# A change to a kernel

A Trainium2 kernel in raw Bass. Each change is traced through the code before it is run; then its result is given, and at the end why.

## The inputs

From the reference program:

~~~python
kernel_name = 'mk_gnn_ffn_d1_gnn_r32_2652e0'
~~~

The reference program's inputs, by name, type and shape:

~~~text
x: float32 [50000, 256]
src: int32 [50000]
dst: int32 [50000]
L0_gnn_W1: float32 [256, 256]
L0_gnn_b1: float32 [256]
L0_gnn_W2: float32 [256, 256]
L0_gnn_b2: float32 [256]
L0_ffn_sW1: float32 [256, 256]
L0_ffn_sb1: float32 [256]
L0_ffn_sW2: float32 [256, 128]
L0_ffn_sb2: float32 [128]
L0_ffn_sW3: float32 [128, 256]
L0_ffn_sb3: float32 [256]
L0_ffn_eW1: float32 [4, 256, 128]
L0_ffn_eb1: float32 [4, 128]
L0_ffn_eW2: float32 [4, 128, 64]
L0_ffn_eb2: float32 [4, 64]
L0_ffn_eW3: float32 [4, 64, 256]
L0_ffn_eb3: float32 [4, 256]
L0_ffn_gW: float32 [256, 4]
L0_ffn_gb: float32 [4]
~~~

## The kernel

This version passes the check below. Parts that the changes do not touch are left out, as marked.

~~~python
from contextlib import ExitStack
import numpy as np
import concourse.bass as bass
from concourse import mybir
F32, F32R, F16, I32 = mybir.dt.float32, mybir.dt.float32r, mybir.dt.float16, mybir.dt.int32
ALU = mybir.AluOpType
ACT = mybir.ActivationFunctionType
AX = mybir.AxisListType
P = 128
N = 50000
E = 50000
D = 256
FT = D // P
GN = 500
NG = N // GN
SP_ = 125
NS = GN // SP_
EQ = 5
CAP = EQ * P
NT = NG * EQ
EP = 125
EC = E // EP
CB = 5
BK = 5
STR = BK * CB
# ... lines 26 to 31 stand in the diff
NEG_UP = 2 ** 15 - HALF_SRC
NX = 4
H1T = 6
H2T = 3
NB3 = 14
NF1 = 4
L1_BANKS = (0, 1, 4, 5, 0, 1)
# ... lines 39 to 45 stand in the diff
        def sb(name, shape, dt, c=ctx):
            return c.enter_context(nc.sbuf_tensor(name, shape, dt))
        bank = [ctx.enter_context(nc.psum_tensor(f"bank{b}", [P, 512], F32)) for b in range(8)]
        ident_sb = sb("ident_sb", [P, P], F32)
        iota_sb = sb("iota_sb", [P, GN], F32)
        bias12 = sb("bias12", [P, NS, D], F32)
        bl1_sb = sb("bl1_sb", [P, H1T], F32)
        bl2_sb = sb("bl2_sb", [P, H2T], F32)
        gb_sb = sb("gb_sb", [P, NX], F32)
        tie_sb = sb("tie_sb", [P, NX, NX], F32)
        half_neg = sb("half_neg", [P, EQ], F32)
        ones_r = sb("ones_r", [P, 8], F32R)
        zeros_r = sb("zeros_r", [P, 8], F32R)
        w1_hl = sb("w1_hl", [P, 2, FT, D], F32R)
        w2_hl = sb("w2_hl", [P, 2, FT, D], F32R)
        wl1_hl = sb("wl1_hl", [P, 2, FT, H1T * P], F32R)
        wl2_hl = sb("wl2_hl", [P, 2, 6, P], F32R)
        wl3_hl = sb("wl3_hl", [P, 2, H2T, D], F32R)
        gw_hl = sb("gw_hl", [P, 2, FT, 8], F32R)
        b3_r = sb("b3_r", [NB3, D], F32R)
        selg_r = sb("selg_r", [NB3, 2, P], F32R)
        src_of_slot = sb("src_of_slot", [P, NT], I32)
        col_of_slot = sb("col_of_slot", [P, NT], F32)
        rounds_sb = sb("rounds_sb", [1, 1], I32)
        s_passed = sem("lone_waits_passed")
        def wait_alone(eng, on, value):
            eng.wait_ge(on, value)
            if not isinstance(value, int):
                eng.sem_inc(s_passed, 1)
        s_w = sem("weights_loaded")
        s_cst = sem("constants_loaded")
        s_edge_in = sem("edges_loaded")
        s_bs = sem("bias_ready")
        with ExitStack() as c0:
            stage = {}
            parts = (("w1", w1t, w1_hl, 1), ("w2", w2t, w2_hl, 1), ("wl1", wl1, wl1_hl, 1),
                     ("wl2", wl2, wl2_hl, 1), ("wl3", wl3, wl3_hl, 1))
            for nm, ap, hl, _ in parts:
                stage[nm] = sb("st_" + nm, [P, *hl.shape[2:]], F32, c0)
            st_gw = sb("st_gw", [P, FT, NX], F32, c0)
            st_b3 = sb("st_b3", [NB3, D], F32, c0)
            st_b3b = sb("st_b3b", [NB3, D], F32, c0)
            st_sel = sb("st_sel", [NB3, 3, P], F32, c0)
            st_b = sb("st_b", [P, 2, D], F32, c0)
            b3_hi = sb("b3_hi", [NB3, D], F32R, c0)
            b3_lo = sb("b3_lo", [NB3, D], F32, c0)
            s_hi = sem("weight_high_ready")
            s_lo = sem("weight_low_ready")
            with nc.Block() as block:
                @block.sync
                def _(sp):
                    for nm, ap, _, _ in parts:
                        sp.dma_start(stage[nm][:], ap).then_inc(s_w, 16)
                    sp.dma_start(st_gw[:], gw).then_inc(s_w, 16)
                    sp.dma_start(st_b3[:], b3).then_inc(s_w, 16)
                    sp.dma_start(st_sel[:], selg).then_inc(s_w, 16)
                    sp.dma_start(st_b[:], b12.partition_broadcast(P)).then_inc(s_w, 16)
                    sp.dma_start(ident_sb[:], ident).then_inc(s_cst, 16)
                    sp.dma_start(iota_sb[:], iota).then_inc(s_cst, 16)
                    sp.dma_start(bl1_sb[:], bl1).then_inc(s_cst, 16)
                    sp.dma_start(bl2_sb[:], bl2).then_inc(s_cst, 16)
                    sp.dma_start(gb_sb[:], gb.partition_broadcast(P)).then_inc(s_cst, 16)
                    sp.dma_start(tie_sb[:], tie).then_inc(s_cst, 16)
                @block.vector
                def _(dve):
                    dve.wait_ge(s_w, 16 * 9)
                    n = 0
                    for nm, _, hl, _ in parts:
                        dve.tensor_copy(hl[:, 0], stage[nm][:]).then_inc(s_hi, 1)
                        n += 1
                        dve.wait_ge(s_hi, n)
                        dve.tensor_tensor(hl[:, 1], stage[nm][:], hl[:, 0].bitcast(F32),
                                          ALU.subtract).then_inc(s_lo, 1)
                    dve.tensor_copy(gw_hl[:, 0, :, 0:NX], st_gw[:]).then_inc(s_hi, 1)
                    dve.tensor_copy(gw_hl[:, 1, :, 0:NX], st_gw[:]).then_inc(s_hi, 1)
                    dve.memset(gw_hl[:, 1, :, NX:8].bitcast(F32), 0.0).then_inc(s_lo, 1)
                    dve.wait_ge(s_hi, n + 2)
                    dve.tensor_tensor(gw_hl[:, 0, :, NX:8], st_gw[:],
                                      gw_hl[:, 0, :, 0:NX].bitcast(F32),
                                      ALU.subtract).then_inc(s_lo, 1)
                    dve.tensor_copy(b3_hi[:], st_b3[:]).then_inc(s_hi, 1)
                    dve.wait_ge(s_hi, n + 3)
                    dve.tensor_tensor(b3_lo[:], st_b3[:], b3_hi[:].bitcast(F32),
                                      ALU.subtract).then_inc(s_hi, 1)
                    dve.wait_ge(s_hi, n + 4)
                    dve.tensor_scalar(st_b3b[:], b3_lo[:], st_sel[:, 2, 1:2], None,
                                      ALU.mult).then_inc(s_hi, 1)
                    dve.wait_ge(s_hi, n + 5)
                    dve.scalar_tensor_tensor(out=b3_r[:], in0=b3_hi[:].bitcast(F32),
                                             scalar=st_sel[:, 2, 0:1], in1=st_b3b[:],
                                             op0=ALU.mult, op1=ALU.add).then_inc(s_lo, 1)
                    dve.tensor_copy(selg_r[:], st_sel[:, 0:2]).then_inc(s_lo, 1)
                    for s in range(NS):
                        dve.tensor_tensor(bias12[:, s], st_b[:, 0], st_b[:, 1],
                                          ALU.add).then_inc(s_bs, 1)
                    dve.memset(half_neg[:], -0.5).then_inc(s_bs, 1)
# ... lines 142 to 151 stand in the diff
            t0 = sb("t0", [EP, EC], F32, c1)
            t1 = sb("t1", [EP, EC], F32, c1)
            t2 = sb("t2", [EP, EC], F32, c1)
            grp = sb("grp", [EP, EC], F32, c1)
            grp16 = sb("grp16", [EP, EC], F16, c1)
            src_pat = sb("src_pat", [EP, EC], I32, c1)
            src_val = sb("src_val", [EP, EC], F32, c1)
            col16 = sb("col16", [EP, EC], F16, c1)
            rank = sb("rank", [EP, EC], F32, c1)
            slot16 = sb("slot16", [EP, EC], F16, c1)
            tcol = sb("tcol", [EP, EC], F32, c1)
            tmax = sb("tmax", [1, 4], F32, c1)
# ... lines 164 to 180 stand in the diff
            s_rank = sem("ranks_ready")
            def dve_steps(dve):
                count = [0]
                def step(ins):
                    ins.then_inc(s_c, 1)
                    count[0] += 1
                    dve.wait_ge(s_c, count[0])
                return step
            with nc.Block() as block:
                @block.sync
                def _(sp):
                    sp.dma_start(ei[:, 0], src).then_inc(s_edge_in, 16)
# ... lines 193 to 203 stand in the diff
                    step(dve.tensor_copy(ef[:], ei[:]))
# ... lines 205 to 211 stand in the diff
                            oh[:, a], grp16[:, a].unsqueeze(2).to_broadcast([EP, STR, NG]),
                            io16[0:EP, 0:NG].unsqueeze(1).to_broadcast([EP, STR, NG]),
                            ALU.is_equal).then_inc(s_oh, 1)
                    step(dve.scalar_tensor_tensor(out=t1[:], in0=grp[:], scalar=-float(GN),
                                                  in1=ef[:, 0], op0=ALU.mult, op1=ALU.add))
                    step(dve.tensor_scalar(t0[:], t1[:], 1.0 / NS, -0.375, ALU.mult, ALU.add))
                    step(dve.tensor_scalar(t2[:], t0[:], RND, RND, ALU.add, ALU.subtract))
                    step(dve.scalar_tensor_tensor(out=t0[:], in0=t2[:], scalar=-float(NS),
                                                  in1=t1[:], op0=ALU.mult, op1=ALU.add))
                    step(dve.tensor_scalar(t1[:], t0[:], float(SP_), 1.0, ALU.mult, ALU.add))
                    step(dve.tensor_tensor(col16[:], t1[:], t2[:], ALU.add))
                    step(dve.tensor_scalar(t0[:], ef[:, 1], HALF_SRC - 0.5, float(NEG_UP),
                                           ALU.is_gt, ALU.mult))
                    step(dve.tensor_tensor(t1[:], t0[:], ef[:, 1], ALU.add))
                    step(dve.tensor_scalar(t2[:], t1[:], float(F16_LO), None, ALU.add))
                    step(dve.tensor_copy(src_pat[:], t2[:]))
                    step(dve.tensor_copy(src_val[:], src_pat[:].bitcast(F16)[:, 0:2 * EC:2]))
                    dve.wait_ge(s_base, 1)
                    for s_ in range(STR):
# ... lines 231 to 246 stand in the diff
                            dve.wait_ge(s_prod, it * BK + (BK + b + 1))
                            dve.tensor_reduce(rank[:, bass.ds(it * STR + b * CB, CB)], prod[:, b],
                                              AX.X, ALU.add).then_inc(s_rank, 1)
                        for b in range(BK):
                            dve.wait_ge(s_pre, it * BK + (b + 1))
                            dve.tensor_tensor(
                                prod[:, b],
                                bank[b][0:EP, 0:CB * NG].rearrange("p (c g) -> p c g", c=CB),
                                oh[:, bass.ds(it * STR + b * CB, CB)], ALU.mult)\
                               .then_inc(s_prod, 1)
                            if b:
# ... lines 258 to 264 stand in the diff
                                           ALU.subtract))
                    step(dve.tensor_copy(rounds_sb[:], tmax[:, 2:3]))
                @block.tensor
                def _(pe):
# ... lines 269 to 277 stand in the diff
                    with pe.Fori(0, NIT - 2) as it:
                        pe.wait_ge(s_oh, it + 2)
                        for b in range(BK):
                            totals(it + 1, b, False, False)
# ... lines 282 to 313 stand in the diff
            cols1 = sb("cols1", [EP, UNR, CB, NT], F16, c1)
            tpat = sb("tpat", [P, NT], I32, c1)
            tsrc = sb("tsrc", [P, NT], F32, c1)
            tneg = sb("tneg", [P, NT], F32, c1)
            rank_r = sb("rank_r", [EP, EC], F32, c1)
            class TableSems:
                def __init__(self, tag, ahead):
                    self.ahead = ahead
                    self.step = sem(tag + "table_step")
                    self.row1 = sem(tag + "slot_onehots_ready")
                    self.rowv = sem(tag + "slot_sources_ready")
                    self.rowc = sem(tag + "slot_columns_ready")
                    self.col = sem(tag + "table_onehots_ready")
                    self.added = sem(tag + "table_chunks_added")
                    self.sums = sem(tag + "table_sums_done")
                    self.out = sem(tag + "table_written")
            NB = NTI * UNR
            def table_vector(dve, T, r, rk):
                steps = [0]
                def step(ins):
                    ins.then_inc(T.step, 1)
                    steps[0] += 1
                    if steps[0] < 7:
                        dve.wait_ge(T.step, r * 7 + steps[0])
                    else:
                        wait_alone(dve, T.step, r * 7 + 7)
                step(dve.tensor_scalar(t0[:], rk[:], 1.0 / P, -0.498, ALU.mult, ALU.add))
                step(dve.tensor_scalar(t1[:], t0[:], RND, RND, ALU.add, ALU.subtract))
                step(dve.scalar_tensor_tensor(out=t0[:], in0=t1[:], scalar=-float(P),
                                              in1=rk[:], op0=ALU.mult, op1=ALU.add))
                step(dve.tensor_scalar(t2[:], t1[:], 0.0, None, ALU.is_lt))
                step(dve.scalar_tensor_tensor(out=tcol[:], in0=t1[:], scalar=EQ - 0.5, in1=t2[:],
                                              op0=ALU.is_gt, op1=ALU.add))
                step(dve.scalar_tensor_tensor(out=slot16[:], in0=tcol[:], scalar=1000.0,
                                              in1=t0[:], op0=ALU.mult, op1=ALU.add))
                step(dve.scalar_tensor_tensor(out=tcol[:], in0=grp[:], scalar=float(EQ),
                                              in1=t1[:], op0=ALU.mult, op1=ALU.add))
                with dve.Fori(0, NTI) as it:
                    for u in range(UNR):
                        at = it * (UNR * CB) + u * CB
                        dve.wait_ge(T.added, r * (NB + UNR) + it * UNR + (u + 1))
                        dve.tensor_tensor(
                            rows1[:, u],
                            slot16[:, bass.ds(at, CB)].unsqueeze(2).to_broadcast([EP, CB, P]),
                            io16[0:EP, 0:P].unsqueeze(1).to_broadcast([EP, CB, P]),
                            ALU.is_equal).then_inc(T.row1, 1)
                        for j in range(CB):
                            ins = dve.tensor_scalar(cols1[:, u, j], io16[0:EP, 0:NT],
                                                    tcol[:, bass.ds(at + j, 1)], None,
                                                    ALU.is_equal)
                        ins.then_inc(T.col, 1)
                def last(ins, k):
                    ins.then_inc(T.out, 1)
                    dve.wait_ge(T.out, r * 9 + (k + T.ahead))
                dve.wait_ge(T.sums, r + 1)
                dve.tensor_copy(col_of_slot[:], bank[1][:, 0:NT]).then_inc(T.out, 1)
                last(dve.memset(tpat[:], 0), 2)
                last(dve.tensor_copy(tpat[:].bitcast(F16)[:, 0:2 * NT:2], bank[0][:, 0:NT]), 3)
                last(dve.tensor_copy(tsrc[:], tpat[:]), 4)
                last(dve.tensor_scalar(tneg[:], tsrc[:], 2.0 ** 15 - 0.5, -float(NEG_UP),
                                       ALU.is_gt, ALU.mult), 5)
                last(dve.scalar_tensor_tensor(out=tsrc[:], in0=tsrc[:], scalar=1.0 - F16_LO,
                                              in1=tneg[:], op0=ALU.add, op1=ALU.add), 6)
                last(dve.tensor_scalar(tneg[:], col_of_slot[:], 0.5, None, ALU.is_gt), 7)
                last(dve.tensor_tensor(tsrc[:], tsrc[:], tneg[:], ALU.mult), 8)
                dve.tensor_scalar(src_of_slot[:], tsrc[:], -1.0, None, ALU.add).then_inc(T.out, 1)
            def table_pool(pool, T, r):
                with pool.Fori(0, NTI) as it:
                    for u in range(UNR):
                        at = it * (UNR * CB) + u * CB
                        pool.wait_ge(T.row1, r * NB + it * UNR + (u + 1))
                        pool.tensor_tensor(
                            rowsv[:, u, 1], rows1[:, u],
                            col16[:, bass.ds(at, CB)].unsqueeze(2)
                            .to_broadcast([EP, CB, P]), ALU.mult).then_inc(T.rowc, 1)
            def table_scalar(act, T, r):
                with act.Fori(0, NTI) as it:
                    for u in range(UNR):
                        act.wait_ge(T.row1, r * NB + it * UNR + (u + 1))
                        for j in range(CB):
                            ins = act.activation(
                                rowsv[:, u, 0, j], rows1[:, u, j], ACT.Copy,
                                scale=src_val[:, bass.ds(it * (UNR * CB) + (u * CB + j), 1)])
                        ins.then_inc(T.rowv, 1)
            def table_tensor(pe, T, r):
# ... lines 399 to 404 left out
                with pe.Fori(0, NTI) as it:
                    for u in range(UNR):
                        n = r * NB + it * UNR + (u + 1)
                        pe.wait_ge(T.col, n)
                        for v, ready in ((0, T.rowv), (1, T.rowc)):
                            pe.wait_ge(ready, n)
                            for j in range(CB):
# ... lines 412 to 418 left out
            with ExitStack() as cx:
# ... lines 420 to 432 left out
                R = {n: sem("more_" + n) for n in
                     "zeros cleared slots gathered stats rstd vector split sums out added".split()}
                with nc.Block() as block:
                    @block.sync
                    def _(sp):
                        rounds = sp.value_load(rounds_sb[0:1, 0:1], min_val=1, max_val=E // CAP + 1)
                        with sp.If(rounds > 1):
                            sp.wait_ge(R["zeros"], 2)
                            with sp.Fori(0, NG) as g:
                                sp.dma_start(agg_x[bass.ds(g, 1)][0],
                                             r_sum[:].rearrange("p f n -> p (f n)"))\
                                  .then_inc(R["cleared"], 16)
                                sp.dma_start(cnt_x[bass.ds(g, 1)][0], r_cnt[:])\
                                  .then_inc(R["cleared"], 16)
                            sp.wait_ge(R["cleared"], 32 * NG)
                    @block.gpsimd
                    def _(pool):
                        rounds = pool.value_load(rounds_sb[0:1, 0:1], min_val=1,
                                                 max_val=E // CAP + 1)
                        with pool.If(rounds > 1):
                            pool.wait_ge(R["cleared"], 32 * NG)
                            with pool.Fori(0, rounds - 1) as r:
                                table_pool(pool, TX, r)
                                wait_alone(pool, TX.out, r * 9 + 10)
                                with pool.Fori(0, NG) as g:
                                    n = r * NG + g
# ... lines 459 to 476 left out
                                    pool.dma_start(agg_x[bass.ds(g, 1)][0],
                                                   r_sum[:].rearrange("p f n -> p (f n)"),
                                                   accum_op=ALU.add).then_inc(R["added"], 16)
                                    pool.dma_start(cnt_x[bass.ds(g, 1)][0], r_cnt[:],
# ... lines 481 to 483 left out
                    def _(dve):
                        rounds = dve.value_load(rounds_sb[0:1, 0:1], min_val=1,
                                                max_val=E // CAP + 1)
                        with dve.If(rounds > 1):
                            dve.memset(r_sum[:], 0.0).then_inc(R["zeros"], 1)
                            dve.memset(r_cnt[:], 0.0).then_inc(R["zeros"], 1)
# ... lines 490 to 493 left out
                            with dve.Fori(0, rounds - 1) as r:
                                dve.tensor_scalar(rank_r[:], rank_r[:], -float(CAP), None,
                                                  ALU.add).then_inc(R["split"], 1)
                                dve.wait_ge(R["split"], r * (NG + 1) + 3)
                                table_vector(dve, TX, r, rank_r)
                                with dve.Fori(0, NG) as g:
                                    n = r * NG + g
                                    steps = [0]
                                    def step(ins, k=1):
                                        ins.then_inc(R["vector"], 1)
                                        steps[0] += 1
                                        if k:
                                            dve.wait_ge(R["vector"], n * VS + steps[0])
# ... lines 507 to 515 left out
                                    for q in range(EQ):
                                        step(dve.tensor_scalar(
                                            r_rows[:, q, :], r_rows[:, q, :], r_mv[:, q, 0:1],
                                            r_rstd[:, q:q + 1], ALU.subtract, ALU.mult))
# ... lines 520 to 538 left out
                    def _(pe):
                        rounds = pe.value_load(rounds_sb[0:1, 0:1], min_val=1,
                                               max_val=E // CAP + 1)
                        with pe.If(rounds > 1):
                            with pe.Fori(0, rounds - 1) as r:
                                table_tensor(pe, TX, r)
                                with pe.Fori(0, NG) as g:
                                    n = r * NG + g
# ... lines 547 to 580 left out
        with ExitStack() as c2:
# ... lines 582 to 634 left out
            s_more = sem("more_sums_loaded")
            s_agf = sem("all_sums_ready")
            x_v = x.rearrange("(g p s) d -> g p s d", p=SP_, s=NS)
            out_v = out.rearrange("(g p s) d -> g p s d", p=SP_, s=NS)
            s_x = [sem(f"x_loaded{h}") for h in range(2)]
            s_rows = [sem(f"rows_gathered{h}") for h in range(2)]
            s_store = [sem(f"out_stored{h}") for h in range(2)]
# ... lines 642 to 650 left out
            S = {n: sem(n) for n in names}
            class G:
# ... lines 653 to 657 left out
                def at(self):
# ... lines 659 to 679 left out
            def gather(pool, g):
# ... lines 681 to 683 left out
                pool.tensor_copy(slots[g.h][:], src_of_slot[:, bass.ds(g.at() * EQ, EQ)])\
# ... lines 685 to 699 left out
            def edges_vector_nb(dve, g):
                dve.wait_ge(S["e_rstd_ready"], g.n(1, 1))
                dve.scalar_tensor_tensor(out=e_nb[:], in0=e_mv[:, :, 0], scalar=-1.0,
                                         in1=e_rstd[:], op0=ALU.mult,
                                         op1=ALU.mult).then_inc(S["e_nb_ready"], 1)
            def edges_pool_oh(pool, g):
                if g.c:
                    pool.wait_ge(S["e_oh_ready"], g.n(EQ))
                pool.tensor_copy(cols[:], col_of_slot[:, bass.ds(g.at() * EQ, EQ)])\
# ... lines 709 to 725 left out
            def edges_scalar_hi(act, g):
# ... lines 727 to 729 left out
                act.copy(e_hi[:], rows[g.h][:]).then_inc(S["e_hi_ready"], 1)
# ... lines 731 to 753 left out
            def ln1_vector_nb(dve, g):
                dve.wait_ge(S["l1_rstd_ready"], g.n(1, 1))
                dve.scalar_tensor_tensor(out=ln[1]["nb"][:], in0=ln[1]["mv"][:, :, 0], scalar=-1.0,
                                         in1=ln[1]["rstd"][:], op0=ALU.mult,
                                         op1=ALU.mult).then_inc(S["l1_nb_ready"], 1)
# ... lines 759 to 771 left out
            def to_hi(act, dst, g, f, b, done, ready):
                act.wait_ge(S[done], g.n(2 if done != "agg_done" else 3, f + 1))
                act.copy(dst[:, f, :], bank[b][:, 0:GN]).then_inc(S[ready], 1)
# ... lines 775 to 905 left out
            def step_scalar(act, i, more, front, back, prep):
                g, p = i + 1, i + 2
                def ag_high(f):
                    if f == 0 and g.c:
                        act.wait_ge(S["gnn_done"], g.n(2))
                    if more:
                        act.wait_ge(s_agf, g.n(FT, f + 1))
                        act.copy(ag_hi[:, f, :], agf_sb[:, f, :]).then_inc(S["agg_hi_ready"], 1)
# ... lines 914 to 920 left out
                if front:
                    ag_high(1)
                    if not more:
                        act.wait_ge(S["agg_done"], g.n(3, 3))
                        act.copy(cnt_sb[:], bank[6][0:8, 0:GN]).then_inc(S["cnt_ready"], 1)
                if back:
                    act.wait_ge(S["lg_done"], i.n(1, 1))
                    act.copy(lgT_sb[:], bank[7][0:8, 0:GN]).then_inc(S["lgT_ready"], 1)
# ... lines 929 to 939 left out
                def h1_high(t):
# ... lines 941 to 943 left out
                    act.copy(h1_hi[:, t, :], h1f[t % NF1][:]).then_inc(S["h1_hi_ready"], 1)
                if back:
# ... lines 946 to 957 left out
                    act.copy(wT_r[:], bank[6][0:NB3, 0:GN]).then_inc(S["wT_ready"], 1)
                if prep:
                    edges_scalar_norm(act, p)
                if back:
# ... lines 962 to 967 left out
                    def h2_high(t):
# ... lines 969 to 974 left out
                        act.copy(h2_hi[:, t, :], h2f[t][:]).then_inc(S["h2_hi_ready"], 1)
# ... lines 976 to 984 left out
            def gates_vector(dve, i):
                own = [0]
                NGS = 13
                def step(ins):
                    ins.then_inc(S["gates_own"], 1)
                    own[0] += 1
                    dve.wait_ge(S["gates_own"], i.n(NGS, own[0]))
# ... lines 992 to 994 left out
                dve.tensor_reduce(z[:], lg, AX.X, ALU.add).then_inc(S["gate_step"], 1)
# ... lines 996 to 999 left out
                step(dve.tensor_reduce(g1[:], z[:], AX.X, ALU.max))
# ... lines 1001 to 1003 left out
                step(dve.tensor_reduce(g1[:], ga[:], AX.X, ALU.add))
                step(dve.reciprocal(g2[:], g1[:]))
                r = g2[:].unsqueeze(2).to_broadcast(b4)
                step(dve.tensor_tensor(ga[:], ga[:], r, ALU.mult))
# ... lines 1008 to 1013 left out
                step(dve.tensor_reduce(grank[:], gpair[:], AX.X, ALU.add))
                dve.wait_ge(S["exp_ready"], i.n(2, 2))
                step(dve.scalar_tensor_tensor(out=gd[:], in0=grank[:], scalar=1.5, in1=gy[:],
                                              op0=ALU.is_lt, op1=ALU.mult))
                step(dve.tensor_reduce(g1[:], gd[:], AX.X, ALU.add))
# ... lines 1019 to 1021 left out
                step(dve.tensor_tensor(gd[:], gd[:], r, ALU.mult))
# ... lines 1023 to 1028 left out
            def graph_vector(dve, g, j):
# ... lines 1030 to 1035 left out
                for s in (2 * j, 2 * j + 1):
                    dve.scalar_tensor_tensor(
# ... lines 1038 to 1040 left out
                        op0=ALU.mult, op1=ALU.add).then_inc(S["x1_ready"], 1)
# ... lines 1042 to 1047 left out
            def step_vector(dve, i, more, front, back, prep):
# ... lines 1049 to 1106 left out
                def gated(t):
                    dve.wait_ge(S["gate_bc_done"], i.n(2, t + 1))
                    dve.wait_ge(S["h2_relu_ready"], i.n(H2T, t + 1))
                    dve.tensor_tensor(h2f[t][:], h2f[t][:], bank[6 + t][:, 0:GN],
                                      ALU.mult).then_inc(S["h2_gated"], 1)
# ... lines 1112 to 1135 left out
                if front:
# ... lines 1137 to 1139 left out
                    for s in range(NS):
                        dve.tensor_scalar(x1n_sb[:, s, :], x1_sb[g.h][:, s, :],
                                          L["mv"][:, s, 0:1], L["rstd"][:, s:s + 1],
                                          ALU.subtract, ALU.mult).then_inc(S["x1n_ready"], 1)
# ... lines 1144 to 1152 left out
            def load_x(sp, g):
# ... lines 1154 to 1157 left out
                sp.dma_start(x_sb[g.h][:], x_v[bass.ds(g.at(), 1)][0] if not isinstance(g.k, int)
                             else x_v[g.at()]).then_inc(s_x[g.h], 16)
            def load_more(sp, g):
# ... lines 1161 to 1163 left out
                at = bass.ds(g.at(), 1)
                if isinstance(g.k, int):
                    at = slice(g.at(), g.at() + 1)
                sp.dma_start(more_sb[:].rearrange("p f n -> p (f n)"), agg_x[at][0])\
                  .then_inc(s_more, 16)
                sp.dma_start(more_cnt[:], cnt_x[at][0]).then_inc(s_more, 16)
            def step_sync(sp, i, more, back, load):
                if load:
                    load_x(sp, i + 3)
                if more and (not isinstance(i.k, int) or i.c + 2 < NG):
                    load_more(sp, i + 2)
                if back:
                    sp.wait_ge(S["out_ready"], i.n(2, 2))
                    sp.dma_start(out_v[bass.ds(i.at(), 1)][0] if not isinstance(i.k, int)
                                 else out_v[i.at()], out_sb[i.h][:]).then_inc(s_store[i.h], 16)
# ... lines 1179 to 1189 left out
            def steps(run, eng):
                run(eng, G(0, -1))
                run(eng, G(0, 0))
                run(eng, G(0, 1))
                run(eng, G(0, 2))
                with eng.Fori(0, (NG - 6) // 2) as k:
                    run(eng, G(k, 3))
                    run(eng, G(k, 4))
                for c in range(NG - 3, NG):
                    run(eng, G(0, c))
            def flags(i):
                if not isinstance(i.k, int):
                    return dict(front=True, back=True, prep=True, load=True)
                return dict(front=i.c + 1 < NG, back=i.c >= 0, prep=i.c + 2 < NG,
                            load=i.c + 3 < NG)
# ... lines 1205 to 1210 left out
            with nc.Block() as block:
                @block.sync
                def _(sp):
                    def program(more):
# ... lines 1215 to 1218 left out
                        def run(e, i):
                            f = flags(i)
                            step_sync(e, i, more, f["back"], f["load"])
                        steps(run, sp)
                        for h in range(2):
                            sp.wait_ge(s_store[h], 16 * (NG // 2))
                    either(sp, program)
                @block.gpsimd
                def _(pool):
                    pool.wait_ge(S["rows_cleared"], 2)
                    gather(pool, G(0, 0))
                    gather(pool, G(0, 1))
                    layernorm_pool(pool, G(0, 0), 0, e_mv, "e", EQ)
                    edges_pool_oh(pool, G(0, 0))
                    layernorm_pool(pool, G(0, 0), 1, ln[1]["mv"], "l1", NS)
                    xb_pool(pool, G(0, 0))
                    def run(e, i):
                        f = flags(i)
                        step_pool(e, i, f["front"], f["prep"], f["load"])
                    steps(run, pool)
                @block.vector
                def _(dve):
                    for h in range(2):
                        dve.memset(rows[h][:], 0.0).then_inc(S["rows_cleared"], 1)
                    dve.memset(wst[:], 1.0).then_inc(S["rows_cleared"], 1)
                    dve.wait_ge(S["rows_cleared"], 3)
                    def program(more):
                        p = G(0, 0)
                        edges_vector_a(dve, p)
                        ln1_vector_a(dve, p)
                        edges_vector_nb(dve, p)
                        ln1_vector_nb(dve, p)
                        edges_vector_lo(dve, p)
                        def run(e, i):
                            f = flags(i)
                            step_vector(e, i, more, f["front"], f["back"], f["prep"])
                        steps(run, dve)
                    either(dve, program)
                @block.scalar
                def _(act):
                    def program(more):
                        edges_scalar_norm(act, G(0, 0))
                        edges_scalar_hi(act, G(0, 0))
                        ln1_scalar(act, G(0, 0))
                        def run(e, i):
                            f = flags(i)
                            step_scalar(e, i, more, f["front"], f["back"], f["prep"])
                        steps(run, act)
                    either(act, program)
                @block.tensor
                def _(pe):
                    def run(e, i):
                        f = flags(i)
                        step_tensor(e, i, f["front"], f["back"])
                    steps(run, pe)
def _rows(a):
    return np.ascontiguousarray(a)
def kernel(**inputs):
    import concourse.bacc as bacc
    from concourse.bass_utils import run_bass_kernel_spmd
    v = {k: np.asarray(a) for k, a in inputs.items()}
    f = "L0_ffn_"
    def tiles(w):
        return _rows(w.reshape(w.shape[0] // P, P, w.shape[1]).transpose(1, 0, 2))
    e1 = v[f + "eW1"]
    l1 = np.concatenate([e1[e] for e in range(NX)] + [v[f + "sW1"]], axis=1)
    e2 = v[f + "eW2"]
    half = np.zeros_like(e2[0])
    l2 = np.stack([np.concatenate([e2[e], half] if e % 2 == 0 else [half, e2[e]], axis=1)
                   for e in range(NX)] + [v[f + "sW2"][0:P], v[f + "sW2"][P:2 * P]], axis=1)
    l3 = np.concatenate([v[f + "eW3"].reshape(NX * 64, D), v[f + "sW3"]], axis=0)
    b1 = np.concatenate([v[f + "eb1"].reshape(-1), v[f + "sb1"]]).reshape(H1T, P).T
    b2 = np.concatenate([v[f + "eb2"].reshape(-1), v[f + "sb2"]]).reshape(H2T, P).T
    b3 = np.concatenate([v[f + "eb3"]] * 3 + [v[f + "sb3"][None]] * 2, axis=0)
    selg = np.zeros((NB3, 3, P), np.float32)
    for e in range(NX):
        for k in range(2):
            selg[k * NX + e, e // 2, (e % 2) * 64:(e % 2) * 64 + 64] = 1
    low = np.array([0] * 8 + [1] * 4 + [0, 1])
    selg[:, 2, 0] = 1 - low
    selg[:, 2, 1] = low
# ... lines 1300 to 1305 stand in the diff
        "b12": np.stack([v["L0_gnn_b1"], v["L0_gnn_b2"]]),
# ... lines 1307 to 1313 stand in the diff
    }
    nc = bacc.Bacc("TRN2", target_bir_lowering=False, num_devices=1)
    arrays, args = {}, {}
    for name, a in named.items():
        a = _rows(a)
        arrays["in_" + name] = a
        args[name] = nc.dram_tensor("in_" + name, a.shape, mybir.dt.from_np(a.dtype),
                                    kind="ExternalInput").ap()
    out = nc.dram_tensor("out", (N, D), F32, kind="ExternalOutput").ap()
    agg_x = nc.dram_tensor("agg_x", (NG, P, FT * GN), F32, kind="Internal").ap()
    cnt_x = nc.dram_tensor("cnt_x", (NG, 8, GN), F32, kind="Internal").ap()
    build(nc, out=out, agg_x=agg_x, cnt_x=cnt_x, **args)
    return run_bass_kernel_spmd(nc, [arrays], core_ids=[0]).results[0]["out"]
~~~

## The check

Each version is built for the chip and then run in the instruction-level simulator with its race detector on. The run must end, and the outputs must be finite and agree with the reference within bounds. A version can fail by a data race, a semaphore race, a deadlock, NaN or inf, wrong values, a read of memory that it has not written, or a refusal by the build. The simulator fills memory that was never written with NaN and refuses most reads of bytes that still belong to an earlier tile. The race detector takes semaphore waits and drains, with what follows from them, as order. Queue order serves between TensorE's matmuls and transposes, except in the row-tile case below; on another engine it does not order a compute instruction's write after an earlier compute instruction's read, whatever the distance. It also counts as data races, when nothing orders them, two engines on one PSUM bank and 32-partition quadrant, reads included; two matmuls from different row tiles of one tiling mode into one bank and quadrant; and two Pool instructions in which different Q7 cores both read or both write the same 16 partitions, the cores being counted from each operand's start partition. A wait on an engine's compute instruction covers its earlier compute instructions. Most reads of SBUF or PSUM bytes last written under another tensor's name are refused, padding included.

## Change 1, to the kernel above

~~~diff
--- before.py
+++ after.py
@@ -26,6 +26,7 @@
 NIT = EC // STR
 UNR = 4
 NTI = EC // (UNR * CB)
+LR = 96
 LOW = 32
 F16_LO = 1024
 HALF_SRC = 25000
@@ -39,7 +40,7 @@
 EPS = 1e-5
 RND = 12582912.0
 def build(nc, x, src, dst, w1t, w2t, b12, wl1, bl1, wl2, bl2, wl3, b3, gw, gb,
-          ident, upper16, iota16, iota, selg, tie, out, agg_x, cnt_x):
+          ident, bases16, upper16, iota16, iota, selg, tie, out, agg_x, cnt_x):
     with ExitStack() as ctx:
         def sem(name):
             return ctx.enter_context(nc.semaphore(name))
@@ -142,10 +143,10 @@
                     dve.memset(ones_r[:].bitcast(F32), 1.0).then_inc(s_bs, 1)
                     dve.memset(zeros_r[:].bitcast(F32), 0.0).then_inc(s_bs, 1)
         with ExitStack() as c1:
-            up16 = sb("up16", [EP, EP], F16, c1)
+            up16 = sb("up16", [EP, EP + 1], F16, c1)
+            base16 = sb("base16", [EP + 1, EP + 1], F16, c1)
             io16 = sb("io16", [P, GN], F16, c1)
-            ones16 = sb("ones16", [EP, EP], F16, c1)
-            units_row = sb("units_row", [1, EP], F16, c1)
+            ones16 = sb("ones16", [EP, EP + 1], F16, c1)
             zero16 = sb("zero16", [EP, GN], F16, c1)
             ei = sb("ei", [EP, 2, EC], I32, c1)
             ef = sb("ef", [EP, 2, EC], F32, c1)
@@ -164,17 +165,16 @@
             c_oh = ExitStack()
             oh = sb("oh", [EP, EC, NG], F16, c_oh)
             prod = sb("prod", [EP, BK, CB, NG], F32, c_oh)
-            base = sb("base", [1, STR + 1, NG], F32, c_oh)
-            base_t = sb("base_t", [1, STR, NG], F32, c_oh)
-            base_hi = sb("base_hi", [1, STR, NG], F16, c_oh)
-            run16 = sb("run16", [1, STR, NG], F16, c_oh)
+            base = sb("base", [EP + 1, STR + 1, NG], F32, c_oh)
+            base_t = sb("base_t", [EP + 1, STR, NG], F32, c_oh)
+            base_hi = sb("base_hi", [EP + 1, STR, NG], F16, c_oh)
+            run16 = sb("run16", [EP + 1, STR, NG], F16, c_oh)
             s_c = sem("sort_step")
             s_c0 = sem("sort_constants_loaded")
             s_oh = sem("group_onehots_ready")
             s_one = sem("ones_ready")
             s_tot = sem("stream_totals_ready")
             s_base = sem("stream_bases_ready")
-            s_next = sem("next_prefix_in_psum")
             s_run = sem("running_prefix_ready")
             s_pre = sem("prefix_in_psum")
             s_prod = sem("prefix_selected")
@@ -193,11 +193,11 @@
                     sp.dma_start(ei[:, 1], dst).then_inc(s_edge_in, 16)
                     sp.dma_start(io16[:], iota16).then_inc(s_c0, 16)
                     sp.dma_start(up16[:], upper16).then_inc(s_c0, 16)
+                    sp.dma_start(base16[:], bases16).then_inc(s_c0, 16)
                 @block.vector
                 def _(dve):
                     step = dve_steps(dve)
                     dve.memset(ones16[:], 1.0).then_inc(s_one, 1)
-                    dve.memset(units_row[:], float(LOW)).then_inc(s_one, 1)
                     dve.memset(zero16[:], 0.0).then_inc(s_one, 1)
                     dve.memset(base[:, 0], 0.0).then_inc(s_base, 1)
                     dve.wait_ge(s_edge_in, 32)
@@ -205,7 +205,7 @@
                     step(dve.tensor_scalar(t0[:], ef[:, 0], 1.0 / GN, -0.499, ALU.mult, ALU.add))
                     step(dve.tensor_scalar(grp[:], t0[:], RND, RND, ALU.add, ALU.subtract))
                     step(dve.tensor_copy(grp16[:], grp[:]))
-                    dve.wait_ge(s_c0, 32)
+                    dve.wait_ge(s_c0, 48)
                     for k in range(NIT):
                         a = slice(k * STR, (k + 1) * STR)
                         dve.tensor_tensor(
@@ -231,16 +231,17 @@
                         dve.wait_ge(s_tot, s_ // CB + 1)
                         dve.tensor_tensor(
                             base[:, s_ + 1], base[:, s_],
-                            bank[s_ // CB][0:1, (s_ % CB) * NG:(s_ % CB + 1) * NG],
+                            bank[s_ // CB][0:EP + 1, (s_ % CB) * NG:(s_ % CB + 1) * NG],
                             ALU.add).then_inc(s_base, 1)
                         dve.wait_ge(s_base, s_ + 2)
                     step(dve.tensor_scalar(base_t[:], base[:, 0:STR], 1.0 / LOW, -0.49,
                                            ALU.mult, ALU.add))
                     step(dve.tensor_scalar(base_hi[:], base_t[:], RND, RND, ALU.add,
                                            ALU.subtract))
-                    dve.scalar_tensor_tensor(out=run16[:], in0=base_hi[:], scalar=-float(LOW),
-                                             in1=base[:, 0:STR], op0=ALU.mult,
-                                             op1=ALU.add).then_inc(s_run, BK)
+                    dve.tensor_copy(run16[0:LR], base_hi[0:LR]).then_inc(s_base, 1)
+                    dve.scalar_tensor_tensor(out=run16[LR:EP + 1], in0=base_hi[LR:EP + 1],
+                                             scalar=-float(LOW), in1=base[LR:EP + 1, 0:STR],
+                                             op0=ALU.mult, op1=ALU.add).then_inc(s_run, BK)
                     dve.nop().then_inc(s_prod, BK)
                     with dve.Fori(0, NIT) as it:
                         def selected(b):
@@ -258,7 +259,7 @@
                                 selected(b - 1)
                         selected(BK - 1)
                     dve.wait_ge(s_rank, NIT * BK)
-                    step(dve.tensor_reduce(tmax[:, 0:1], base[:, STR], AX.X, ALU.max))
+                    step(dve.tensor_reduce(tmax[:, 0:1], base[0:1, STR], AX.X, ALU.max))
                     step(dve.tensor_scalar(tmax[:, 1:2], tmax[:, 0:1], 1.0 / CAP, 0.4995,
                                            ALU.mult, ALU.add))
                     step(dve.tensor_scalar(tmax[:, 2:3], tmax[:, 1:2], RND, RND, ALU.add,
@@ -269,9 +270,9 @@
                     def onehots(at):
                         return oh[:, bass.ds(at, CB)].rearrange("p c g -> p (c g)")
                     def totals(k, b, first, last):
-                        return pe.matmul(bank[b][0:1, 0:CB * NG], ones16[:, 0:1],
+                        return pe.matmul(bank[b][0:EP + 1, 0:CB * NG], ones16[:],
                                          onehots(k * STR + b * CB), start=first, stop=last)
-                    pe.wait_ge(s_one, 3)
+                    pe.wait_ge(s_one, 2)
                     pe.wait_ge(s_oh, 1)
                     for b in range(BK):
                         totals(0, b, True, False)
@@ -282,32 +283,27 @@
                     pe.wait_ge(s_oh, NIT)
                     for b in range(BK):
                         totals(NIT - 1, b, False, True).then_inc(s_tot, 1)
-                    pe.wait_ge(s_c0, 32)
+                    pe.wait_ge(s_c0, 48)
+                    pe.wait_ge(s_base, STR + 2)
                     with pe.Fori(0, NIT) as it:
                         for b in range(BK):
                             n = it * BK + b
                             at = it * STR + b * CB
                             run = run16[:, b * CB:(b + 1) * CB].rearrange("p c g -> p (c g)")
-                            high = base_hi[:, b * CB:(b + 1) * CB].rearrange("p c g -> p (c g)")
-                            o = bank[b][0:EP, 0:CB * NG]
+                            o = bank[b][0:EP + 1, 0:CB * NG]
                             pe.wait_ge(s_prod, n + 1)
                             pe.wait_ge(s_run, n + 1)
-                            pe.matmul(o, ones16[0:1, :], run, start=True, stop=False)
-                            pe.matmul(o, units_row[:], high, start=False, stop=False)
+                            pe.matmul(o, base16[:], run, start=True, stop=False)
                             pe.matmul(o, up16[:], onehots(at), start=False,
                                       stop=True).then_inc(s_pre, 1)
-                            o = bank[BK + b % 3][0:EP, 0:CB * NG]
-                            pe.wait_ge(s_run, n + (BK - 1))
-                            pe.matmul(o, ones16[0:1, :], run, start=True, stop=False)
-                            pe.matmul(o, ones16[:], onehots(at), start=False,
-                                      stop=True).then_inc(s_next, 1)
                 @block.scalar
                 def _(act):
                     with act.Fori(0, NIT) as it:
                         for b in range(BK):
-                            act.wait_ge(s_next, it * BK + (b + 1))
-                            act.copy(run16[:, b * CB:(b + 1) * CB].rearrange("p c g -> p (c g)"),
-                                     bank[BK + b % 3][0:1, 0:CB * NG]).then_inc(s_run, 1)
+                            act.wait_ge(s_pre, it * BK + (b + 1))
+                            act.copy(run16[LR:EP + 1, b * CB:(b + 1) * CB]
+                                     .rearrange("p c g -> p (c g)"),
+                                     bank[b][LR:EP + 1, 0:CB * NG]).then_inc(s_run, 1)
             c_oh.close()
             rows1 = sb("slot_oh", [EP, UNR, CB, P], F16, c1)
             rowsv = sb("slot_val", [EP, UNR, 2, CB, P], F16, c1)
@@ -1300,6 +1296,9 @@
     tie = np.zeros((P, NX, NX), np.float32)
     for e in range(NX):
         tie[:, e, :e] = -1.1754944e-38
+    bases16 = np.zeros((EP + 1, EP + 1), np.float16)
+    bases16[0, :EP] = LOW
+    bases16[EP, :] = 1
     named = {
         "x": v["x"], "src": v["src"].reshape(EP, EC), "dst": v["dst"].reshape(EP, EC),
         "w1t": tiles(v["L0_gnn_W1"].T), "w2t": tiles(v["L0_gnn_W2"].T),
@@ -1307,7 +1306,8 @@
         "wl1": tiles(l1), "bl1": b1, "wl2": l2, "bl2": b2, "wl3": tiles(l3), "b3": b3,
         "gw": tiles(v[f + "gW"]), "gb": v[f + "gb"],
         "ident": np.eye(P, dtype=np.float32),
-        "upper16": np.triu(np.ones((EP, EP)), 1).astype(np.float16),
+        "bases16": bases16,
+        "upper16": np.triu(np.ones((EP, EP + 1)), 1).astype(np.float16),
         "iota16": np.tile(np.arange(GN), (P, 1)).astype(np.float16),
         "iota": np.tile(np.arange(1, GN + 1), (P, 1)).astype(np.float32),
         "selg": selg, "tie": tie,
~~~

### Trace

1. The hunks, in order.
- `LR = 96` is added.
- `build` gains `bases16`.
- `up16` and `ones16` become [125, 126]; `base16` [126, 126] F16 is new; `units_row` goes.
- `base`, `base_t`, `base_hi`, `run16` grow from 1 to 126 partitions; `s_next` goes.
- A third DMA on `s_c0` loads `base16`; the `units_row` memset on `s_one` goes.
- The DVE wait on `s_c0` goes from 32 to 48.
- The base adds read `bank[0..4][0:126]`; `run16[0:96]` is copied from `base_hi` (+1 on `s_base`); the low part is written to `run16[96:126]`.
- `tmax` reads `base[0:1, STR]`.
- `totals` writes 126 partitions; the `s_one` wait goes from 3 to 2.
- PE waits `s_c0` 48 and `s_base` 27; each trip has two matmuls into `bank[b][0:126]`; the group in banks 5 to 7 goes; ACT waits `s_pre` and copies `bank[b][96:126]` into `run16[96:126]`.
- The host builds `bases16` and widens `upper16`.

2. Constants. EC = 400, STR = 25, NIT = 16, NG = 100, CB·NG = 500 columns, BK = 5. A row of 500 fp32 is 2000 bytes, inside one 2 KiB bank.

3. Do the setup semaphores still match? `s_c0` now has three DMAs, 48 in all, and both waits are for 48, the full count. `s_one` has two memsets (`ones16`, `zero16`), and `pe.wait_ge(s_one, 2)` is the full count. Both agree.

4. `s_base`. The memset gives 1. The add for s_ = 0 gives 2, met by `dve.wait_ge(s_base, s_ + 2)`; s_ = 24 gives 26. The new `tensor_copy` gives 27 = STR + 2. All increments come from DVE, and each of the first 26 is waited on before the next is issued. `pe.wait_ge(s_base, STR + 2)` can therefore only be met by the copy.

5. Are all bytes written before their first read? `totals` with lhsT `ones16` [125, 126] writes the same totals on partitions 0 to 125 of banks 0 to 4, first matmul `start=True`. `base[:, 0]` is memset on all 126 partitions. The adds fill `base[:, 1..25]`; `base_t` and `base_hi` follow through `step`, which waits for each. `run16[0:96]` comes from the copy and `run16[96:126]` from the `scalar_tensor_tensor`, so all 126 rows that the matmul streams are written under the name `run16`. Both read `base_hi` after its `step` wait, and they write disjoint partitions. `base16` is covered by the wait for 48.

6. Are the operands legal? The new DVE op has `base_hi[96:126]` and `base[96:126]`, both starting in quadrant 3, so the two SBUF inputs start together. The matmul `base16[:]` has K = 126 and M = 126, both at most 128, starting at partition 0; `up16` has K = 125, M = 126. The ACT copy reads PSUM fp32 and writes SBUF F16 from partition 96, a quadrant start. SBUF use per partition barely moves: a one-partition tensor already reserved its bytes on all partitions, `base16` adds 252 bytes, `units_row` frees 250.

7. Do the values hold? Output column m < 125 of the first matmul is 32·`run16[0]` + `run16[125]`, which is 32·high + low. Column 125 has `bases16[0, 125]` = 0, so it receives the low part only. `np.triu(..., 1)` on [125, 126] puts ones in all of column 125, so partition 125 gains the full count of the chunk: the next running value, as the removed group computed. ACT also copies partitions 96 to 124 into `run16`; rows 96 to 124 of `bases16` are zero, so these add nothing while finite in F16. They are ranks within a group, about 500 on average, far under the F16 limit. The arithmetic is equivalent.

8. PE loop counts. `s_prod` starts at 5 from the nop, `s_run` at 5 from the `scalar_tensor_tensor`. Trip 0, b = 0 to 4 (n = 0 to 4), needs 1 to 5 on both and passes at once; `s_run` jumps to 5 after the base adds have read banks 0 to 4, each of which was waited on. Trip 1, b = 0 (n = 5) needs `s_prod` ≥ 6, the first `prod` product, which read bank 0, and `s_run` ≥ 6, the first ACT copy, which read bank 0 and wrote `run16[96:126, 0:5]`. Trip 8, b = 2 (n = 42) needs 43, ACT copy and product number 38, which belong to trip 7, b = 2. The last, n = 79, needs 80, number 75: trip 14, b = 4. So PE overwrites a bank only after both readers are done.

9. Does the ACT write to `run16` overtake the PE read of it? `act.wait_ge(s_pre, it * BK + (b + 1))` waits on the second matmul of the group, and a wait on an engine's compute instruction covers its earlier compute instructions, so the `base16` matmul has finished streaming `run`. The removed wait `pe.wait_ge(s_run, n + (BK - 1))` guarded banks 5 to 7 only, which this loop no longer uses. No wait asks for a count that never comes: `s_pre` reaches 80, `s_run` 85, `s_prod` 85.

10. Who reads `bank[b]` after `s_pre`? DVE: `dve.wait_ge(s_pre, it * BK + (b + 1))`, then the product reads `bank[b][0:EP, 0:CB * NG]`, partitions 0 to 124, quadrants 0 to 3. ACT: `act.wait_ge(s_pre, it * BK + (b + 1))`, then it reads `bank[b][LR:EP + 1, 0:CB * NG]`, partitions 96 to 125, quadrant 3. Before the change ACT read banks 5 to 7 and DVE banks 0 to 4. Now both share bank b in quadrant 3.

11. Does anything order these two reads? At it = 0, b = 0 both are released by `s_pre` = 1. ACT's loop holds one wait, on `s_pre`, and none on `s_prod`. DVE's loop waits on `s_pre` and on `s_prod`, its own semaphore, and never on `s_run`; the diff adds no such wait. By way of PE: `s_pre` = 1 follows PE waits met by the initial 5s, which precede both reads and say nothing about either. So neither read comes after the other. The Trainium skill, page "PSUM — Partial Sum Buffer", states that two engines on one bank and quadrant at once collide, a ScalarE read with a VectorE read included, and the check counts this as a data race. The same pair recurs on all 80 trips.

12. Remaining places. `base[0:1, STR]` is written by the last add and matches the one partition of `tmax`. The final ACT copies (trip 15) have no printed waiter before the block ends; what follows in `table_tensor` is partly left out and comes later than step 11.

13. Weighing. Steps 3 to 9 show matching counts, written operands, legal shapes and equivalent values, so the build should accept and nothing should hang before the prefix loop. The unordered DVE and ACT reads of bank 0, quadrant 3, on the first trip exist on every schedule, since no semaphore chain joins them. The forecast is a data race, a PSUM bank conflict.

Verdict before the run: it fails with a data race (chance of passing: 4 in 100).

### Result

The version failed with a data race.

~~~text
PsumBankConflict: PSUM bank conflict (core 0): DVE READ(bank0) and the earlier Activation READ(bank0) both use PSUM bank 0, partitions 96-127, and nothing orders them: the earlier instruction is Activation instruction #1 and engine DVE is only synchronized with Activation instructions through #0.
Prior Instruction I-545 : ACT TensorCopy wait:S[prefix_in_psum]>=R[Activation_tmp_542] out=[dt.float16@run16_set+240000:[[2500, 30], [1, 500]]] in=[dt.float32@bank0_set+49152:[[512, 30], [1, 500]]]  update:S[running_prefix_ready]++1
Current Instruction I-272 : DVE TensorTensor out=[dt.float32@prod_set:[[2500, 125], [1, 500]]] in=[dt.float32@bank0_set:[[512, 125], [1, 500]], dt.float16@oh_set:R[DVE_tmp_279][[40000, 125], [1, 500]]] op=AluOpType.mult  update:S[prefix_selected]++1
~~~

## Trying a fix

Steps 10 and 11 found this fault: ACT's `bank[b][LR:EP + 1, ...]` copy and DVE's product are the message's two reads of bank 0, partitions 96-127, each released by `s_pre`. A repair can put one read after the other; `s_prod` already counts DVE's products.

~~~diff
--- before.py
+++ after.py
@@ -301,5 +301,5 @@
                     with act.Fori(0, NIT) as it:
                         for b in range(BK):
-                            act.wait_ge(s_pre, it * BK + (b + 1))
+                            act.wait_ge(s_prod, it * BK + (BK + b + 1))
                             act.copy(run16[LR:EP + 1, b * CB:(b + 1) * CB]
                                      .rearrange("p c g -> p (c g)"),
~~~

The nop gives 5, so product n brings `s_prod` to n + 6, the count ACT now awaits. That product itself waited for `s_pre`, so ACT still follows both matmuls. PE group n + 5 waits for copy n, so the cycle PE, DVE, ACT advances without deadlock: `s_prod` ends at 85, the last count asked. The remaining risk is a fault hidden behind the first, such as one in the later table stage; the printed counts make a pass likely. Chance of passing: 88 in 100.

The patched version passed the check.

The run confirms that with ACT waiting for `s_prod` the bank conflict is gone, and that the counts and values hold; it was not run on a chip. The patch cures the fault: each ACT copy now starts after the product that reads the same bank. It gives up the overlap of those two reads and no part of the change. For n of 5 and above, PE's `s_prod` wait is now implied by its `s_run` wait.

## Why change 1 failed

Two engines may not use one PSUM bank and quadrant unordered, reads included; the check says so, and so does the Trainium skill, page "PSUM — Partial Sum Buffer". Before the change separate banks protected these lines: ScalarE read banks 5 to 7, VectorE banks 0 to 4.

A chip would be harmed when the reads overlap: that page reports error 1004 and wrong data for a ScalarE read against a VectorE read (not run here).

The trace in hindsight. Steps 10 and 11 decided it. Step 11's "all 80 trips" is a miscount: the loop has NIT = 16 trips of BK = 5 chunks, so the pair recurs on 80 chunks in 16 trips; the verdict does not rest on it. Step 7's "about 500 on average" is E / NG, the average size of a group and not of a rank, which only runs up to its group's size; the patched version keeps those lines and agrees with the reference in the simulator. Step 12's doubt about the last ACT copies rested on left-out lines. The patched version adds no waiter for those copies and passes, so they were not a second fault under this check.

To carry over. When a change merges two PSUM outputs into one bank, list every engine that reads or writes the bank and the quadrants each touches. Two readers on different engines that are released only by the same producer semaphore are not ordered with each other. Where they share a bank and quadrant, one must come after the other's completion, by semaphore waits and drains, with what follows from them; otherwise they must be kept in different banks or quadrants.
